# Moving the gate's scale-and-add for all but the last two chunks from GpSimd to VectorE, and reordering the VectorE step around it

A Trainium2 kernel in raw Bass, reviewed for correctness before it was run.

## The reference

~~~python
import numpy as np
import jax
import jax.numpy as jnp
def _softmax(x, axis=-1):
    return jax.nn.softmax(x, axis=axis)
def _gelu(x):
    return jax.nn.gelu(x, approximate=True)
def _silu(x):
    return jax.nn.silu(x)
def _sigmoid(x):
    return jax.nn.sigmoid(x)
def _layernorm(x, axis=-1, eps=1e-05):
    m = jnp.mean(x, axis=axis, keepdims=True)
    v = jnp.var(x, axis=axis, keepdims=True)
    return (x - m) / jnp.sqrt(v + eps)
def _scatter_add(tgt, idx, src, axis=0):
    return tgt.at[idx].add(src)
def _segment_sum(src, seg, n):
    return jax.ops.segment_sum(src, seg, n)
kernel_name = 'mk_recurrent_d1_jaxref_r2_4894c2'
def setup_inputs(seed: int=0):
    np.random.seed(seed)
    _w = jnp.asarray
    def _L0_attn_setup():
        import jax, jax.numpy as jnp
        import numpy as np
        LN_EPS = 1e-05
        key = jax.random.key(seed)
        ks = jax.random.split(key, 5)
        B, S, E, H = (4, 512, 512, 16)
        sd = E ** (-0.5)
        return {'x': jax.random.normal(ks[0], (B, S, E), jnp.float32), 'Wq': jax.random.normal(ks[1], (E, E), jnp.float32) * sd, 'Wk': jax.random.normal(ks[2], (E, E), jnp.float32) * sd, 'Wv': jax.random.normal(ks[3], (E, E), jnp.float32) * sd, 'bias_table': jax.random.normal(ks[4], (2 * S - 1, H), jnp.float32) * 0.02, 'ln_gamma': jnp.ones((E,), jnp.float32), 'ln_beta': jnp.zeros((E,), jnp.float32)}
    _L0_attn_in = _L0_attn_setup()
    def _L0_ffn_setup():
        import jax, jax.numpy as jnp
        import numpy as np
        import math
        BETA = 0.9
        THRESHOLD = 1.0
        NUM_STEPS = 5
        ALPHA = 2.0
        @jax.custom_vjp
        def spike_fn(u):
            return (u > 0).astype(u.dtype)
        def _spike_fwd(u):
            return (spike_fn(u), u)
        def _spike_bwd(u, g):
            s = jnp.pi / 2.0 * ALPHA * u
            return (g * (ALPHA / 2.0) / (1.0 + s * s),)
        spike_fn.defvjp(_spike_fwd, _spike_bwd)
        key = jax.random.key(seed)
        k1, k2, k3 = jax.random.split(key, 3)
        n_embd = 512
        x = jax.random.normal(k1, (4, 1024, n_embd), dtype=jnp.float32)
        W_fc = jax.random.normal(k2, (4 * n_embd, n_embd), dtype=jnp.float32) / math.sqrt(n_embd)
        W_proj = jax.random.normal(k3, (n_embd, 4 * n_embd), dtype=jnp.float32) / math.sqrt(4 * n_embd)
        return {'x': x, 'W_fc': W_fc, 'W_proj': W_proj}
    _L0_ffn_in = _L0_ffn_setup()
    _d = {'L0_attn_x': _L0_attn_in['x'], 'L0_attn_Wq': _L0_attn_in['Wq'], 'L0_attn_Wk': _L0_attn_in['Wk'], 'L0_attn_Wv': _L0_attn_in['Wv'], 'L0_attn_bias_table': _L0_attn_in['bias_table'], 'L0_attn_ln_gamma': _L0_attn_in['ln_gamma'], 'L0_attn_ln_beta': _L0_attn_in['ln_beta'], 'L0_ffn_W_fc': _L0_ffn_in['W_fc'], 'L0_ffn_W_proj': _L0_ffn_in['W_proj']}
    _x0 = _d['L0_attn_x']
    _d['L0_attn_x'] = jax.random.normal(jax.random.fold_in(jax.random.key(seed), 1), (8, 1024, 512), dtype=_x0.dtype)
    del _x0
    return _d
def reference(L0_attn_x, L0_attn_Wq, L0_attn_Wk, L0_attn_Wv, L0_attn_bias_table, L0_attn_ln_gamma, L0_attn_ln_beta, L0_ffn_W_fc, L0_ffn_W_proj):
    def _L0_attn_ref(x, Wq, Wk, Wv, bias_table, ln_gamma, ln_beta):
        import jax, jax.numpy as jnp
        import numpy as np
        LN_EPS = 1e-05
        B, S, E = x.shape
        H = bias_table.shape[1]
        d = E // H
        scale = E ** (-0.5)
        q = (x @ Wq.T).reshape(B, S, H, d).transpose(0, 2, 1, 3)
        k = (x @ Wk.T).reshape(B, S, H, d).transpose(0, 2, 1, 3)
        v = (x @ Wv.T).reshape(B, S, H, d).transpose(0, 2, 1, 3)
        attn = jax.nn.softmax(jnp.einsum('bhsd,bhtd->bhst', q, k) * scale, axis=-1)
        rel_idx = jnp.arange(S)[:, None] - jnp.arange(S)[None, :] + (S - 1)
        rel_bias = bias_table[rel_idx].transpose(2, 0, 1)
        attn = attn + rel_bias[None]
        out = jnp.einsum('bhst,bhtd->bhsd', attn, v)
        out = out.transpose(0, 2, 1, 3).reshape(B, S, E)
        mu = out.mean(-1, keepdims=True)
        var = out.var(-1, keepdims=True)
        out = (out - mu) * jax.lax.rsqrt(var + LN_EPS) * ln_gamma + ln_beta
        return out
    def _L0_ffn_ref(x, W_fc, W_proj):
        import jax, jax.numpy as jnp
        import numpy as np
        import math
        BETA = 0.9
        THRESHOLD = 1.0
        NUM_STEPS = 5
        ALPHA = 2.0
        @jax.custom_vjp
        def spike_fn(u):
            return (u > 0).astype(u.dtype)
        def _spike_fwd(u):
            return (spike_fn(u), u)
        def _spike_bwd(u, g):
            s = jnp.pi / 2.0 * ALPHA * u
            return (g * (ALPHA / 2.0) / (1.0 + s * s),)
        spike_fn.defvjp(_spike_fwd, _spike_bwd)
        h = jnp.square(jax.nn.relu(jnp.einsum('bsd,fd->bsf', x, W_fc)))
        y = jnp.einsum('bsf,df->bsd', h, W_proj)
        def step(mem, _):
            reset = jax.lax.stop_gradient(spike_fn(mem - THRESHOLD))
            mem_new = BETA * mem + y - reset * THRESHOLD
            spk = spike_fn(mem_new - THRESHOLD)
            return (mem_new, spk)
        mem0 = jnp.zeros_like(y)
        _, spks = jax.lax.scan(step, mem0, None, length=NUM_STEPS)
        return jnp.sum(spks, axis=0) / NUM_STEPS
    x = L0_attn_x
    xn = _layernorm(x, axis=-1)
    s = _L0_attn_ref(xn, L0_attn_Wq, L0_attn_Wk, L0_attn_Wv, L0_attn_bias_table, L0_attn_ln_gamma, L0_attn_ln_beta)
    g = _silu(_L0_ffn_ref(xn, L0_ffn_W_fc, L0_ffn_W_proj))
    x = x + s * g
    return x
_drawn_inputs = setup_inputs
def setup_inputs(seed=0):
    import zlib
    import numpy as np
    out = dict(_drawn_inputs(seed))
    spreads = {'L0_attn_ln_gamma': (1.0, 0.2), 'L0_attn_ln_beta': (0.0, 0.1)}
    factors = {'L0_attn_Wq': 6.036, 'L0_attn_Wk': 5.863}
    for name, (base, spread) in spreads.items():
        noise = np.random.default_rng([zlib.crc32(name.encode()), seed]).standard_normal(out[name].shape)
        drawn = base * np.exp(spread * noise) if base else spread * noise
        out[name] = jnp.asarray(drawn.astype(out[name].dtype))
    for name, factor in factors.items():
        out[name] = (out[name] * factor).astype(out[name].dtype)
    return out
~~~

## The kernel before

This version passed the check below.

Parts that the change does not touch are left out, as marked.

~~~python
import math
from contextlib import ExitStack
import numpy as np
import concourse.bass as bass
from concourse import mybir
ALU = mybir.AluOpType
ACT = mybir.ActivationFunctionType
F32 = mybir.dt.float32
F16 = mybir.dt.float16
BF16 = mybir.dt.bfloat16
I32 = mybir.dt.int32
AX = mybir.AxisListType.X
P = 128
BANK = 512
LN_EPS = 1e-5
STEPS = 5
BETA = 0.9
EXPONENT = 0x7F800000
EXP_LN_SET = 6
EB = 4
FB = 16
TERMS = ((0, 0), (0, 1), (1, 0))
# ... lines 23 to 48 left out
class SpikingGate:
    def __init__(self, nc, ctx, d):
        self.nc, self.d = nc, d
        sem = lambda name: ctx.enter_context(nc.semaphore(name))
        sb = lambda name, shape: ctx.enter_context(nc.sbuf_tensor(name, shape, F32))
# ... lines 54 to 56 left out
        self.gamma_beta = sb("gamma_beta", [P, 2, 512])
        self.gamma, self.beta = self.gamma_beta[:, 0, :], self.gamma_beta[:, 1, :]
        self.y, self.spikes = self.recurrence_or_probs[:, 1], self.recurrence_or_probs[:, 2]
        self.product = self.spikes
        self.thresholds = spike_thresholds()
        self.further = gate_steps()
        self.gate = self.gate_or_tokens[:, 0:4]
        self.last_y = self.gate
        self.base = self.x_or_gate
        self.xT_first = self.gate_or_tokens[:, 4:12].rearrange("p a n -> p (a n)").bitcast(F16).rearrange(
            "p (a k s) -> p a k s", a=2, k=EB)
        self.y_ready = sem("y_ready")
        self.counted = sem("counted")
        self.gated = sem("gated")
        self.sig_done = sem("sig_done")
        self.norm_loaded = sem("norm_loaded")
        self.base_loaded = sem("base_loaded")
        self.multiplied = sem("multiplied")
        self.last_counted = sem("last_counted")
        self.gate_stored = sem("gate_stored")
    def load_base(self, eng, c):
        wait(eng, self.gate_stored, c * 32)
        eng.dma_start(self.base[:], self.d["x"].rearrange("(c t p) e -> c p t e", p=P, t=4)[c]).then_inc(self.base_loaded, 16)
    def multiply(self, c, t):
        pool, gate, product, done = self.nc.gpsimd, self.gate[:, t, :], self.product[:, t, :], (c * 4 + t) * 3
        if t == 0:
            pool.wait_ge(self.norm_loaded, 32)
            pool.wait_ge(self.base_loaded, c * 16 + 16)
        pool.wait_ge(self.gated, c * 4 + t + 1)
        self.nc.gpsimd.tensor_tensor(product, gate, self.beta, ALU.mult).then_inc(self.multiplied, 1)
        pool.wait_ge(self.multiplied, done + 1)
        self.nc.gpsimd.tensor_tensor(self.base[:, t, :], self.base[:, t, :], product, ALU.add).then_inc(self.multiplied, 1)
        pool.wait_ge(self.multiplied, done + 2)
        self.nc.gpsimd.tensor_tensor(gate, gate, self.gamma, ALU.mult).then_inc(self.multiplied, 1)
        pool.wait_ge(self.multiplied, done + 3)
    def last_step(self, n, gate):
        pool, NC = self.nc.gpsimd, self.d["x"].shape[0] // 512
        if n < 36:
            t, i, adds = n // 9, (n % 9 + 1) // 2, n % 9 and n % 9 % 2 == 0
            spare = self.last_y[:, 0, :] if t == 3 else gate[:, t + 1, :]
            if n == 0:
                pool.wait_ge(self.y_ready, NC * 4)
            if adds:
                self.nc.gpsimd.tensor_tensor(gate[:, t, :], gate[:, t, :], spare, ALU.add).then_inc(self.last_counted, 1)
            else:
                self.nc.gpsimd.tensor_scalar(spare if i else gate[:, t, :], self.last_y[:, t, :], self.thresholds[i],
                                             self.further[i], ALU.is_ge, ALU.mult).then_inc(self.last_counted, 1)
            pool.wait_ge(self.last_counted, n + 1)
        else:
            t, m = (n - 36) // 3, (n - 36) % 3
            if n == 36:
                pool.wait_ge(self.base_loaded, NC * 16)
            if m == 0:
                op = self.nc.gpsimd.tensor_tensor(self.last_y[:, t, :], gate[:, t, :], self.beta, ALU.mult)
            elif m == 1:
                op = self.nc.gpsimd.tensor_tensor(self.base[:, t, :], self.base[:, t, :], self.last_y[:, t, :], ALU.add)
            else:
                op = self.nc.gpsimd.tensor_tensor(gate[:, t, :], gate[:, t, :], self.gamma, ALU.mult)
            op.then_inc(self.multiplied, 1)
            pool.wait_ge(self.multiplied, (NC - 1) * 12 + n - 35)
    def store(self, eng, c, gate=None):
        eng.wait_ge(self.multiplied, c * 12 + 12)
        for name, tiles in (("gate", self.gate if gate is None else gate), ("base", self.base[:])):
            eng.dma_start(self.d[name].rearrange("(c t p) e -> c p t e", p=P, t=4)[c], tiles).then_inc(self.gate_stored, 16)
    def count_spikes(self, c, t, i):
        dve, y, spikes = self.nc.vector, self.y[:, t, :], self.spikes[:, t, :]
        if i == 0:
            dve.wait_ge(self.y_ready, c * 4 + t + 1)
            wait(dve, self.multiplied, c * 12)
            op = self.nc.vector.tensor_scalar(spikes, y, self.thresholds[0], None, ALU.is_ge)
        else:
            dve.wait_ge(self.counted, c * 20 + t * STEPS + i)
            op = self.nc.vector.scalar_tensor_tensor(spikes, y, self.thresholds[i], spikes, ALU.is_ge, ALU.add)
        op.then_inc(self.counted, 1)
    def gate_tile(self, c, t):
        dve, gate = self.nc.vector, self.gate[:, t, :]
        dve.wait_ge(self.sig_done, c * 12 + t * 3 + 3)
        self.nc.vector.scalar_tensor_tensor(gate, self.spikes[:, t, :], 1.0 / STEPS, gate,
                                            ALU.mult, ALU.mult).then_inc(self.gated, 1)
    def sigmoid(self, c, t, i):
        act, gate = self.nc.scalar, self.gate[:, t, :]
        if i == 0:
            act.wait_ge(self.counted, c * 20 + t * STEPS + STEPS)
            if t == 0:
                wait(act, self.gate_stored, c * 32)
            op = self.nc.scalar.activation(gate, self.spikes[:, t, :], ACT.Exp, scale=-1.0 / STEPS)
        else:
            act.wait_ge(self.sig_done, c * 12 + t * 3 + i)
            if i == 1:
                op = self.nc.scalar.activation(gate, gate, ACT.Ln, bias=1.0)
            else:
                op = self.nc.scalar.activation(gate, gate, ACT.Exp, scale=-1.0)
        op.then_inc(self.sig_done, 1)
HEADS = 16
HD = 32
HG = 4
S = 1024
TB = S // P
SLOT_STEPS = 16
SCALE = 512.0 ** -0.5
TW = S
TABLE_COLS = S - 1 + P
ROWS = 3 * HD
TILE_LAG = 3
WEIGH_LAG = 3
TURN_AT = {6: (1, 0), 7: (1, 2), 13: (2, 0), 14: (2, 2)}
FIRST_TILES = 2 * (SLOT_STEPS - TILE_LAG)
FIRST_QK_MID = {14 * 8 + 6: 1}
FIRST_QK_END = {14 * 8 + 5: 0, 14 * 8 + 6: 2, 14 * 8 + 7: 3}
SQUARE_AT = {14: (0, 0), 15: (1, 0), 16: (2, 0)}
QKV_AT = {22: 0, 23: 1, 30: 2}
QKV_LO_AT = {23: 0, 30: 1, 31: 2}
TURNS_AT = ({4: (0, 1), 5: (2, 3)}, {3: (0, 1), 4: (2, 3)})
TURNS_LO_AT = ({5: (0, 1), 6: (2, 3)}, {4: (0, 1), 5: (2, 3)})
GATES_AT = ({4: (0,), 5: (1,), 6: (2,)}, {4: (0,), 6: (1, 2)}, {4: (0,), 5: (1,), 6: (2,)})
class FirstGroup:
    def __init__(self, nc, ctx):
        self.nc = nc
        sem = lambda name: ctx.enter_context(nc.semaphore(name))
        shared = ctx.enter_context(nc.sbuf_tensor("x_or_queries", [P, 3, 4, 512], F32))
        half = lambda i: shared[:, i].rearrange("p a n -> p (a n)").bitcast(F16)
        self.x_in, self.xn = shared[:, 0], shared[:, 1]
        self.xn_part = half(2).rearrange("p (a t n) -> p a t n", a=2, t=4)
        self.turns = shared[:, 0].rearrange("p a n -> p (a n)").rearrange("p (j t n) -> p j t n", j=4, t=2)
        self.turn_part = half(1).rearrange("p (a j t n) -> p a j t n", a=2, j=4, t=2)
        self.nat = half(0).rearrange("p (w a s) -> p w a s", w=2, a=2)
        self.qst = half(1).rearrange("p (j s) -> p j s", j=HG)
        self.kst = half(2).rearrange("p (j s) -> p j s", j=HG)
        self.ones_set = sem("first_ones_set")
        self.qk_ps = sem("qk_ps")
        self.qk_hi = sem("qk_hi")
        self.qk_read = sem("qk_read")
        self.stacked = [sem(f"stacked{j}") for j in range(HG)]
        self.nmax = ctx.enter_context(nc.sbuf_tensor("nmax", [P, 2, HG, TB], F32))
        self.den = ctx.enter_context(nc.sbuf_tensor("den", [P, 2, HG, TB], F32))
        self.lnd = ctx.enter_context(nc.sbuf_tensor("lnd", [P, 2, HG, 4], F32))
        self.sub = ctx.enter_context(nc.sbuf_tensor("sub", [P, 3, HG, 4], F32))
        self.unit = ctx.enter_context(nc.sbuf_tensor("unit", [P, HG, 4], F32))
        self.subT = ctx.enter_context(nc.sbuf_tensor("subT", [P, 2, 4, HG, HD], F16))
        self.sub_rows = ctx.enter_context(nc.sbuf_tensor("sub_rows", [P, 2, 512], F16))
# ... lines 197 to 211 left out
    def subtracted(self, pool, G, par, half):
# ... lines 213 to 215 left out
        wait(pool, self.rows_ps, n - 1)
        wait(pool, step, base)
        columns = lambda r: self.subT[:, half, :, :, r].rearrange("p q j -> p j q")
        self.nc.gpsimd.tensor_tensor(sub[:, 0], self.nmax[:, par, :, half * 4:half * 4 + 4], self.lnd[:, half],
                                     ALU.subtract).then_inc(step, 1)
        for r in range(2):
            pool.wait_ge(step, base + 2 * r + 1)
            self.nc.gpsimd.tensor_tensor(columns(r), sub[:, r], self.unit[:], ALU.mult).then_inc(step, 1)
            pool.wait_ge(step, base + 2 * r + 2)
            self.nc.gpsimd.tensor_tensor(sub[:, r + 1], sub[:, r], columns(r), ALU.subtract).then_inc(step, 1)
        pool.wait_ge(step, base + 5)
        self.nc.gpsimd.tensor_tensor(columns(2), sub[:, 2], self.unit[:], ALU.mult).then_inc(step, 1)
    def ln_sums(self, act, G, par, half):
# ... lines 229 to 251 left out
PAIRS = FB // 2
HALF = 256
RINGW = 3
PRODUCTS = 7
FROM_A12, FROM_S2, FROM_S3, FROM_S1, FROM_S4, FROM_A22 = 1, 2, 3, 4, 5, 6
TURN_3, TURN_2, TURN_1, TURN_4 = 0, 1, 2, 3
BY_TENSOR = 2
def feed_forward(nc, d, w, spiking, first, NC):
    TURNED = 2 * EB * 16
    LAST = NC * PAIRS - 1
    with ExitStack() as ctx:
        sb = lambda name, shape, dt: ctx.enter_context(nc.sbuf_tensor(name, shape, dt))
        pt = lambda name, shape, dt: ctx.enter_context(nc.psum_tensor(name, shape, dt))
        sem = lambda name: ctx.enter_context(nc.semaphore(name))
# ... lines 266 to 372 left out
        SCALE_FC, SCALE_PR, SCALE_Q, SCALE_K, SCALE_V = 12, 13, 14, 15, 16
        FC, PROJ, QKV = 0, 1, 2
        STEPS_OF = (3, 4, 6)
# ... lines 376 to 406 left out
        def _(sp):
# ... lines 408 to 411 left out
            def turn(c, par):
                wait(sp, multiplied, (c - 1) * PAIRS * PRODUCTS)
                wait(sp, xt_stored, (c - 1) * 32)
                def block(part, t, k):
                    sp.dma_start(xnT[:, par, part, k, t * P:(t + 1) * P], xn_part[:, part, t, k * P:(k + 1) * P],
                                 transpose=True).then_inc(xt_turned[((1, 3), (2, 0))[t // 2][k // 2]], 16)
                if c <= BY_TENSOR:
                    for part, done in ((0, xn_hi), (1, xn_lo)):
                        for t in range(4):
                            sp.wait_ge(done, (c - 1) * 4 + t + 1)
                            for k in range(EB):
                                block(part, t, k)
# ... lines 424 to 432 left out
            def chunk(c, par):
# ... lines 434 to 446 left out
                if c == 1:
                    sp.wait_ge(fc_lo, PAIRS * 4)
                    for dst, name in ((spiking.gamma, "gamma"), (spiking.beta, "beta")):
                        sp.dma_start(dst, bass.AP(tensor=d[name].tensor, offset=0, ap=[[0, P], [1, 512]])).then_inc(norm_loaded, 16)
                    sp.wait_ge(pr_lo, FB)
                if c >= 1:
# ... lines 453 to 468 left out
                if c + 1 == BY_TENSOR:
                    sp.wait_ge(turn_lo, BY_TENSOR * 4)
                    load_x(BY_TENSOR + 1)
                if c == 0:
# ... lines 473 to 502 left out
        def _(pool):
            def sum_quarters(p):
# ... lines 505 to 508 left out
                a11, a12, a21, a22 = quarter(p, 0, 0), quarter(p, 0, 1), quarter(p, 1, 0), quarter(p, 1, 1)
                nc.gpsimd.tensor_tensor(s1, a21, a22, ALU.add).then_inc(fc_summed, 1)
                pool.wait_ge(fc_summed, p * 4 + 1)
                nc.gpsimd.tensor_tensor(s2, s1, a11, ALU.subtract).then_inc(fc_summed, 1)
# ... lines 513 to 515 left out
            def make_turns(c):
# ... lines 517 to 519 left out
                pool.wait_ge(turns_made, c * 4 + 1)
                nc.gpsimd.tensor_tensor(turns[:, TURN_2], turns[:, TURN_3], b11, ALU.add).then_inc(turns_made, 1)
                nc.gpsimd.tensor_tensor(turns[:, TURN_1], b12, b11, ALU.subtract).then_inc(turns_made, 1)
                pool.wait_ge(turns_made, c * 4 + 3)
                nc.gpsimd.tensor_tensor(turns[:, TURN_4], b21, turns[:, TURN_2], ALU.subtract).then_inc(turns_made, 1)
            def join_quarter(c, q, done):
                if done == 0:
                    pool.wait_ge(xn_hi, c * 4)
                    pool.wait_ge(xn_lo, c * 4)
                pool.wait_ge(xt_turned[q], c * TURNED)
                nc.gpsimd.tensor_tensor(xn[:, q, :].rearrange("p (k s) -> p k s", k=2), natural(c % 2, 0, q), natural(c % 2, 1, q),
                                        ALU.add).then_inc(sum_made, 1)
            def turned_sum(c, q, a, b, op, done):
                pool.wait_ge(sum_made, (c - 1 - BY_TENSOR) * 8 + done)
                nc.gpsimd.tensor_tensor(xn[:, q, :], xn[:, a, :], xn[:, b, :], op).then_inc(sum_made, 1)
            nc.gpsimd.memset(ident[:], 0.0).then_inc(ident_step, 1)
            pool.wait_ge(ident_step, 1)
            nc.gpsimd.affine_select(out=ident[:], in_=ident[:], compare_op=ALU.not_equal, fill=1.0,
                                    base=0, pattern=[[-1, P]], channel_multiplier=1).then_inc(ident_step, 1)
            pool.wait_ge(ident_step, 2)
            nc.gpsimd.tensor_copy(w["identh"][:], ident[:]).then_inc(ident_step, 1)
            pool.wait_ge(ident_step, 3)
            first.set_constants(pool)
            sum_quarters(0)
            make_turns(0)
            for p in range(1, 5):
                sum_quarters(p)
            make_turns(1)
            for p in range(5, PAIRS):
                sum_quarters(p)
            for c in range(1, BY_TENSOR):
                make_turns(c + 1)
                for t in range(4):
                    spiking.multiply(c - 1, t)
            for c in range(BY_TENSOR, NC - 1):
                join_quarter(c + 1, 2, 0)
                join_quarter(c + 1, 0, 1)
                turned_sum(c + 1, 0, 0, 2, ALU.subtract, 2)
                spiking.multiply(c - 1, 0)
                join_quarter(c + 1, 1, 3)
                turned_sum(c + 1, 2, 2, 1, ALU.subtract, 4)
                turned_sum(c + 1, 1, 0, 1, ALU.add, 5)
                join_quarter(c + 1, 3, 6)
                turned_sum(c + 1, 3, 3, 1, ALU.subtract, 7)
                for t in range(1, 4):
                    spiking.multiply(c - 1, t)
            wait_turned(pool, NC - 1)
            nc.gpsimd.memset(first.kst[ROWS:ROWS + SUBTRACTED], 1.0).then_inc(first.ones_set, 1)
            pool.wait_ge(first.ones_set, 1)
            for t in range(4):
                spiking.multiply(NC - 2, t)
                if t == 0:
                    first.subtracted(pool, 0, 0, 0)
        @block.tensor
        def _(pe):
            last_read = [None, None]
            def take_bank(i):
                if last_read[i]:
                    pe.wait_ge(*last_read[i])
            def turn_quarter(c, j):
                take_bank(j % 2)
                pe.wait_ge(turn_hi, (c - 1) * 4 + j + 1)
                pe.wait_ge(turn_lo, (c - 1) * 4 + j + 1)
                for part in range(2):
                    for k in range(2):
                        for t in range(2):
                            at = part * BANK + k * HALF + t * P
                            last = nc.tensor.transpose(turned_bank(j)[:, at:at + P], turn_part[:, part, j, t, k * P:(k + 1) * P],
                                                       w["identh"][:])
                last.then_inc(xs_ps, 1)
                last_read[j % 2] = (xs_copied, (c - 1) * 8 + j * 2 + 2)
            def column_sums(n):
# ... lines 592 to 603 left out
                for c in range(4):
                    part = square_of(n)[:, c * BANK:(c + 1) * BANK]
                    if n < 4:
                        last = nc.tensor.matmul(ps_y[:, n, :], ones[:], part, start=(c == 0), stop=(c == 3))
                    elif n < 8:
                        last = nc.tensor.matmul(ps_t[:, 0, :], ones[:], part, start=(n == 4 and c == 0), stop=(n == 7 and c == 3))
                    else:
# ... lines 611 to 619 left out
            def transpose_turn(j):
# ... lines 621 to 626 left out
                last.then_inc(xs_ps, 1)
            def product(n, i):
                c, p = n // PAIRS, n % PAIRS
                par = c % 2
# ... lines 631 to 665 left out
                for k in range(2):
                    for a, b in TERMS:
# ... lines 668 to 673 left out
                        m += 1
                last.then_inc(multiplied, 1)
            def proj(nf, t):
                if nf < 0:
# ... lines 678 to 779 left out
        def _(act):
# ... lines 781 to 795 left out
            def quarters_hi(p, m):
                if m == 0:
                    act.wait_ge(scale_step[FC], STEPS_OF[FC])
                    if p >= RINGW:
                        act.wait_ge(multiplied, (p - RINGW + 1) * PRODUCTS)
                        act.wait_ge(fc_stored[p % RINGW], p // RINGW * 16)
                if m == 2:
# ... lines 803 to 807 left out
            def load_quarters(n):
# ... lines 809 to 811 left out
                if n < PAIRS + RINGW:
                    act.wait_ge(fc_stored[s], made_in(s) * 16)
                act.wait_ge(multiplied, (n - RINGW + 1) * PRODUCTS)
                nc.scalar.dma_start(w["fc"][:, s].rearrange("p i a k n -> p (i a k n)"), d["fc_made"][source]).then_inc(fc_loaded[s], 16)
            def projection_hi(f):
# ... lines 817 to 841 left out
            def turned_hi(c, j):
# ... lines 843 to 847 left out
                else:
                    if j == 0:
                        act.wait_ge(multiplied, (c - 1) * PAIRS * PRODUCTS)
                    act.wait_ge(sum_made, (c - 1 - BY_TENSOR) * 8 + (3, 6, 6, 8)[j])
                    nc.scalar.activation(xnS[c % 2][:, 0, j].rearrange("p k s -> p (k s)"), xn[:, j, :], ACT.Copy).then_inc(turn_hi, 1)
            def copy_turned(c, j):
                if j == 0:
                    wait(act, multiplied, (c - 1) * PAIRS * PRODUCTS)
                    if c == 1:
                        act.wait_ge(fc_lo, 8)
# ... lines 858 to 902 left out
            def snapshot(n, i):
                act.wait_ge(multiplied, n * PRODUCTS + (1, 3, 5)[i])
                if n:
                    act.wait_ge(combined, (n - 1) * 3 + (1, 3, 2)[i])
                nc.scalar.activation(snap[:, i, :], sum_a, ACT.Copy).then_inc(snapped, 1)
            def take_sum(n):
                act.wait_ge(multiplied, n * PRODUCTS + 6)
                wait(act, sq_done, 2 * n - 1)
                nc.scalar.activation(u12, sum_a, ACT.Copy).then_inc(snapped, 1)
# ... lines 912 to 1049 left out
        def _(dve):
# ... lines 1051 to 1055 left out
            def at_least(which, columns):
                dve.wait_ge(normed[which], len(columns))
                for c in columns:
                    nc.vector.tensor_scalar(norms[:, c:c + 1], norms[:, c:c + 1], 1e-18, None, ALU.max).then_inc(normed[which], 1)
            def powers_of_two(which, first, count, roots):
                step = scale_step[which]
                dve.wait_ge(rooted[which], roots)
                nc.vector.tensor_scalar(work[:, first:first + count].bitcast(I32), work[:, first - 4:first - 4 + count].bitcast(I32),
                                        EXPONENT, None, ALU.bitwise_and).then_inc(step, 1)
                dve.wait_ge(step, 1)
                nc.vector.reciprocal(work[:, first + 9:first + 9 + count], work[:, first:first + count]).then_inc(step, 1)
            def quarters_lo(p, m):
                dve.wait_ge(fc_hi, p * 4 + m + 1)
# ... lines 1069 to 1118 left out
            def variances(c):
# ... lines 1120 to 1125 left out
                wait(dve, newton, c * 4)
                nc.vector.tensor_scalar(rs[:, 0, :], mv[:, :, 1], LN_EPS, None, ALU.add).then_inc(stat_ready, 1)
            def refine(c):
                dve.wait_ge(rstd_guess, c + 1)
# ... lines 1130 to 1132 left out
                dve.wait_ge(newton, c * 4 + 2)
                nc.vector.tensor_scalar(rs[:, 5, :], rs[:, 4, :], -0.5, 1.5, ALU.mult, ALU.add).then_inc(newton, 1)
                dve.wait_ge(newton, c * 4 + 3)
                nc.vector.tensor_tensor(rs[:, 6, :], rs[:, 5, :], rs[:, 2, :], ALU.mult).then_inc(newton, 1)
# ... lines 1137 to 1156 left out
            def part_lo(c, t):
# ... lines 1158 to 1160 left out
                nc.vector.tensor_tensor(xn_part[:, 1, t, :], xn[:, t, :], xn_part[:, 0, t, :], ALU.subtract).then_inc(xn_lo, 1)
            def turned_lo(c, j):
                dve.wait_ge(turn_hi, (c - 1) * 4 + j + 1)
                if c <= BY_TENSOR:
# ... lines 1165 to 1174 left out
            def first_max(n, s):
# ... lines 1176 to 1180 left out
                if i == 0:
                    dve.wait_ge(multiplied, (NC - 1) * PAIRS * PRODUCTS)
                    dve.wait_ge(xt_stored, (NC - 1) * 32)
                wait(dve, first.sum_done, i - 1)
                nc.vector.tensor_scalar(s_first[:, i % 2, :], ps_t[:].rearrange("p a n -> p (a n)"), -1.0, None, ALU.mult, ALU.min,
                                        accum_out=first.nmax[:, 0, j, st:st + 1]).then_inc(first.max_done, 1)
            def first_rows_read():
                first.take_rows(dve, ps_t[:, 0, :], 0, 0)
            def hid_lo(nf):
                if nf < 0:
                    return
                f = nf % FB
                dve.wait_ge(hi_done, nf + 1)
                nc.vector.tensor_tensor(hid_part[:, f % 4, 1, :], hid[:, f % 2, :], hid_part[:, f % 4, 0, :],
                                        ALU.subtract).then_inc(lo_done, 1)
            def combine(n, i):
                out, bank, m = ((u11, sum_b, 0), (u22, sum_c, 2), (u21, sum_c, 1))[i]
                dve.wait_ge(multiplied, n * PRODUCTS + (2, 4, 7)[i])
                dve.wait_ge(snapped, n * 4 + (1, 3, 2)[i])
                wait(dve, sq_done, 2 * n - (i == 0))
                nc.vector.tensor_tensor(out, bank, snap[:, m, :], ALU.add).then_inc(combined, 1)
            def count(n, q):
                c, p = n // PAIRS, n % PAIRS
                if c == 0 or not 2 <= p < 6:
                    return
                spiking.count_spikes(c - 1, p - 2, q)
            def step(n):
                c, p = n // PAIRS, n % PAIRS
                ahead = c < NC - 1
                begun, refined, split = prepared(n, 0), prepared(n, 1), (prepared(n, 2), prepared(n, 3))
                whole = split[0] if split[0] and split[0] > BY_TENSOR else None
                split = [part if part and part <= BY_TENSOR else None for part in split]
                summing = BY_TENSOR <= c < NC - 1
                first_max(n - 1, 3)
                if begun:
                    statistics(begun, 0)
                count(n, 0)
                if split[1]:
                    part_lo(split[1], 2)
                if c and p == 7:
                    spiking.gate_tile(c - 1, 3)
                combine(n, 0)
                hid_lo(2 * n - 2)
                first_max(n, 0)
                if 1 <= n <= PAIRS:
                    projection_lo(2 * n - 2)
                    projection_lo(2 * n - 1)
                if n in QKV_LO_AT:
                    qkv_lo(QKV_LO_AT[n], 0)
                if whole:
                    part_lo(whole, 0)
                if summing and p == 6:
                    turned_lo(c + 1, 0)
                if begun:
                    for t in range(1, 4):
                        statistics(begun, t)
                if refined:
                    refine(refined)
                    normalise(refined, 0)
                    normalise(refined, 1)
                count(n, 1)
                if split[0]:
                    part_lo(split[0], 0)
                if whole:
                    part_lo(whole, 1)
                if split[1]:
                    part_lo(split[1], 3)
                if c and p in GATES_AT[ahead * min(c, 2)]:
                    for t in GATES_AT[ahead * min(c, 2)][p]:
                        spiking.gate_tile(c - 1, t)
                count(n, 2)
                if n in QKV_LO_AT:
                    qkv_lo(QKV_LO_AT[n], 1)
                hid_lo(2 * n - 1)
                first_max(n, 1)
                if n in QKV_LO_AT:
                    qkv_lo(QKV_LO_AT[n], 2)
                if n < PAIRS - 1:
                    quarters_lo(n + 1, 0)
                if refined:
                    normalise(refined, 2)
                if whole:
                    part_lo(whole, 2)
                if summing and p in (6, 7):
                    turned_lo(c + 1, 1 if p == 6 else 3)
                count(n, 3)
                combine(n, 1)
                if begun:
                    variances(begun)
                if n < PAIRS - 1:
                    for m in range(1, 4):
                        quarters_lo(n + 1, m)
                if refined:
                    normalise(refined, 3)
                count(n, 4)
                if split[0]:
                    part_lo(split[0], 1)
                if whole:
                    part_lo(whole, 3)
                if c < BY_TENSOR and p in TURNS_LO_AT[c]:
                    for j in TURNS_LO_AT[c][p]:
                        turned_lo(c + 1, j)
                if summing and p == 6:
                    turned_lo(c + 1, 2)
                if n in QKV_LO_AT:
                    qkv_lo(QKV_LO_AT[n], 3)
                if n in FIRST_QK_MID:
                    first_qk_lo(FIRST_QK_MID[n])
                if n == 2 * PAIRS + 1:
                    for m in range(2):
                        dve.wait_ge(summed, 9 + m)
                        largest(QKV, *((4, ps_t[:, 1, :]), (5, ps_t[:, 0, :]))[m])
                if n == 2 * PAIRS + 2:
                    dve.wait_ge(summed, 11)
                    largest(QKV, 2, ps_t[:, 1, :])
                    scale_qkv()
                if n == 2 * PAIRS + 4:
                    spread_qkv()
                first_max(n, 2)
                combine(n, 2)
                if n == 0:
                    scale_proj()
# ... lines 1303 to 1330 left out
SUBTRACTED = 3
VALUES = {0: (0, 0), 2: (0, 1), 4: (1, 0), 6: (1, 1)}
QUERY_KEYS = {12: (0, 0), 14: (0, 1), 16: (1, 0), 18: (1, 1), 20: (2, 0), 22: (2, 1), 24: (3, 0), 26: (3, 1)}
SUM_VALUES, ROWS_1, ROWS_0, OUT_1, OUT_0 = 8, 10, 27, 28, 30
LAST_OUT_1, LAST_OUT_0, LAST_STATISTICS = 20, 23, {24: 0, 25: 1, 26: 2, 27: 3}
ADDED_LATE = 3
STATISTICS = {0: 0, 1: 1, 2: 2, 3: 3}
ROUNDS, NEWTON, HALF_EXPONENT = 3, {19: 0, 20: 1, 21: 2}, 1.8352578702531598e-20
NORMALISE = ({21: 0, 23: 1}, {19: 2, 21: 3})
LAST_NORMALISE = {1: 2, 3: 3}
LAST_GATE = {(-1, 1): range(0, 9), (0, 11): range(9, 12), (0, 12): range(12, 15), (1, 9): range(15, 18), (1, 10): range(18, 21),
             (1, 11): range(21, 24), (1, 12): range(24, 27), (2, 9): range(27, 30), (2, 10): range(30, 33), (2, 11): range(33, 36),
             (2, 12): range(36, 39), (3, 9): range(39, 42), (3, 10): range(42, 45), (3, 11): range(45, 48)}
CONSTS = 1 + TB - 1
FIRST_VALUES = {h: (h // 4, h // 2 % 2, h % 2) for h in range(8)}
LOG_0 = 11
PROBS = 4
RING = 3
AHEAD = 2 * (SLOT_STEPS - TILE_LAG)
def attention(nc, d, w, spiking, first, NB):
    NG = 4 * NB
    NC = 2 * NB
    with ExitStack() as ctx:
        sb = lambda name, shape, dt: ctx.enter_context(nc.sbuf_tensor(name, shape, dt))
        pt = lambda name, shape, dt: ctx.enter_context(nc.psum_tensor(name, shape, dt))
        sem = lambda name: ctx.enter_context(nc.semaphore(name))
# ... lines 1357 to 1458 left out
        LAST_TILE = NG * 32 - 1 - AHEAD
# ... lines 1460 to 1698 left out
        def _(act):
# ... lines 1700 to 1732 left out
            def slot(b, hg):
                s = Slot(b, hg)
                for k in range(SLOT_STEPS):
                    if s.g == 0 and k == 0:
                        act.wait_ge(spiking.gated, (NC - 1) * 4)
                        act.wait_ge(spiking.multiplied, (NC - 1) * 12)
                    if s.main:
                        exp_pair(s, k, 0)
# ... lines 1741 to 1759 left out
        def _(dve):
# ... lines 1761 to 1777 left out
            def copy_acc(g, par, half):
# ... lines 1779 to 1781 left out
                nc.vector.tensor_tensor(outT[:, half, :].rearrange("p (q n) -> p q n", q=4),
                                        acc[:].rearrange("p (q n) -> p q n", q=4),
                                        prefix[:, par, half * 4:half * 4 + 4].unsqueeze(2).broadcast_to([P, 4, P]),
                                        ALU.add).then_inc(acc_read, 1)
            def take_qk(g, u):
                n = g * 4 + 8 + u
# ... lines 1788 to 1813 left out
            def finish_statistics(F, t):
# ... lines 1815 to 1818 left out
                if t == 3:
# ... lines 1820 to 1823 left out
                    dve.wait_ge(fin_stat, F * 9 + 8)
                    nc.vector.tensor_scalar(frs[:, half, 0, :], fmv[:, half, :, 1], LN_EPS, None, ALU.add).then_inc(fin_stat, 1)
            def newton_by_bits(F, m):
                half = F % 2
# ... lines 1828 to 1836 left out
                else:
                    dve.wait_ge(fin_newton, done)
                nc.vector.scalar_tensor_tensor(step, guess, -0.5, variance, ALU.mult, ALU.mult).then_inc(fin_newton, 1)
                dve.wait_ge(fin_newton, done + 1)
                nc.vector.tensor_tensor(step, step, guess, ALU.mult).then_inc(fin_newton, 1)
                dve.wait_ge(fin_newton, done + 2)
                nc.vector.scalar_tensor_tensor(frs[:, half, 6, :] if m == ROUNDS - 1 else guess, step, 1.5, guess,
                                               ALU.add, ALU.mult).then_inc(fin_newton, 1)
            def newton(F):
                half = F % 2
                done = (2 * NB - 2) * ROUNDS * 3 + half * 4
                dve.wait_ge(fin_guess, half + 1)
                nc.vector.tensor_tensor(frs[:, half, 3, :], frs[:, half, 2, :], frs[:, half, 2, :], ALU.mult).then_inc(fin_newton, 1)
                dve.wait_ge(fin_newton, done + 1)
                nc.vector.tensor_tensor(frs[:, half, 4, :], frs[:, half, 3, :], frs[:, half, 0, :], ALU.mult).then_inc(fin_newton, 1)
                dve.wait_ge(fin_newton, done + 2)
                nc.vector.tensor_scalar(frs[:, half, 5, :], frs[:, half, 4, :], -0.5, 1.5, ALU.mult, ALU.add).then_inc(fin_newton, 1)
                dve.wait_ge(fin_newton, done + 3)
                nc.vector.tensor_tensor(frs[:, half, 6, :], frs[:, half, 5, :], frs[:, half, 2, :], ALU.mult).then_inc(fin_newton, 1)
                dve.wait_ge(fin_newton, done + 4)
            def add_late(k):
                width, par = bias_width(k), (HG - 1) % 2
# ... lines 1859 to 1865 left out
                tile = prob[:, k % PROBS, :, :width]
                nc.vector.tensor_tensor(tile, tile, toep[:, par, :, at:at + width], ALU.add).then_inc(late_biased, 1)
            def finish_normalise(F, t):
                half, n = F % 2, F * 4 + t
# ... lines 1870 to 1881 left out
                nc.vector.scalar_tensor_tensor(row, row, frs[:, half, 6, t:t + 1], base,
                                               ALU.mult, ALU.add).then_inc(fin_norm, 1)
            def take_misc(b, hg, s, h):
                if h == SUM_VALUES and s.main:
# ... lines 1886 to 1938 left out
        def _(pool):
            def add_bias(b, hg, k):
# ... lines 1941 to 1947 left out
                tile = prob[:, k % PROBS, :, :width]
                nc.gpsimd.tensor_tensor(tile, tile, toep[:, par, :, at:at + width], ALU.add).then_inc(biased, 1)
            def slot(b, hg):
                s = Slot(b, hg)
# ... lines 1952 to 1967 left out
def attention_gated_by_spikes(nc, x, fcT, prT, qT, kT, vT, tableT, gamma, beta, out):
    tokens = x.shape[0]
    xnT = nc.dram_tensor("xnT", [tokens // 512, 2, EB * P, 512], F16).ap()
    fc_made = nc.dram_tensor("fc_made", [PAIRS, P, PRODUCTS * 2 * 2 * P], F16).ap()
    gate = nc.dram_tensor("gate", [tokens, EB * P], F32).ap()
    base = nc.dram_tensor("base", [tokens, EB * P], F32).ap()
    table_ext = nc.dram_tensor("table_ext", [tableT.shape[0], TABLE_COLS], F32).ap()
    table_rows = nc.dram_tensor("table_rows", [tableT.shape[0], P, TABLE_COLS], F32).ap()
    d = dict(x=x, fcT=fcT, prT=prT, qT=qT, kT=kT, vT=vT, tableT=tableT, gamma=gamma, beta=beta,
             table_ext=table_ext, table_rows=table_rows, xnT=xnT, fc_made=fc_made, gate=gate, base=base, out=out)
    with ExitStack() as ctx:
        sb = lambda name, shape, dt: ctx.enter_context(nc.sbuf_tensor(name, shape, dt))
# ... lines 1980 to 1985 left out
        with ExitStack() as stage:
            w["fc"] = stage.enter_context(nc.sbuf_tensor("w_fc", [P, RINGW, PRODUCTS, 2, 2, P], F16))
            w["pr"] = stage.enter_context(nc.sbuf_tensor("w_pr", [P, 2, FB, 512], F16))
            feed_forward(nc, d, w, spiking, first, tokens // 512)
        attention(nc, d, w, spiking, first, tokens // S)
def kernel(**inputs):
# ... lines 1992 to 2008 left out
    for name, a in laid_out.items():
        a = _np.ascontiguousarray(a)
        arrays[name] = a
        args.append(nc.dram_tensor(name, a.shape, _mybir.dt.from_np(a.dtype), kind="ExternalInput").ap())
    tokens, width = laid_out["in_x"].shape
    args.append(nc.dram_tensor("result", (tokens, width), _mybir.dt.float32, kind="ExternalOutput").ap())
# ... lines 2015 to 2018 left out
~~~

## The change

The three elementwise operations per token tile that turn a gate into `gate*gamma` and `base + gate*beta` leave the GpSimd queue for chunks 0 to NC-3. GpSimd can then run its joins and turned sums without waiting for gates. `multiply_part` issues one operation at a time on VectorE, and `MULTIPLY_AT` spreads the twelve operations of a chunk over steps 5 to 8. To make room, one `turned_lo` moves to the middle of the next step, and the third spike count and `combine(n, 1)` change places inside the step. GpSimd keeps chunk NC-2 and the final chunk, with a new wait on its own last sums.

~~~diff
--- before.py
+++ after.py
@@ -88,8 +88,22 @@
         self.nc.gpsimd.tensor_tensor(self.base[:, t, :], self.base[:, t, :], product, ALU.add).then_inc(self.multiplied, 1)
         pool.wait_ge(self.multiplied, done + 2)
         self.nc.gpsimd.tensor_tensor(gate, gate, self.gamma, ALU.mult).then_inc(self.multiplied, 1)
         pool.wait_ge(self.multiplied, done + 3)
+    def multiply_part(self, c, t, m):
+        dve, gate, product, done = self.nc.vector, self.gate[:, t, :], self.product[:, t, :], (c * 4 + t) * 3
+        if m == 0:
+            if t == 0:
+                dve.wait_ge(self.norm_loaded, 32)
+                dve.wait_ge(self.base_loaded, c * 16 + 16)
+            dve.wait_ge(self.gated, c * 4 + t + 1)
+            op = self.nc.vector.tensor_tensor(product, gate, self.beta, ALU.mult)
+        elif m == 1:
+            dve.wait_ge(self.multiplied, done + 1)
+            op = self.nc.vector.tensor_tensor(self.base[:, t, :], self.base[:, t, :], product, ALU.add)
+        else:
+            op = self.nc.vector.tensor_tensor(gate, gate, self.gamma, ALU.mult)
+        op.then_inc(self.multiplied, 1)
     def last_step(self, n, gate):
         pool, NC = self.nc.gpsimd, self.d["x"].shape[0] // 512
         if n < 36:
             t, i, adds = n // 9, (n % 9 + 1) // 2, n % 9 and n % 9 % 2 == 0
@@ -166,9 +180,13 @@
 SQUARE_AT = {14: (0, 0), 15: (1, 0), 16: (2, 0)}
 QKV_AT = {22: 0, 23: 1, 30: 2}
 QKV_LO_AT = {23: 0, 30: 1, 31: 2}
 TURNS_AT = ({4: (0, 1), 5: (2, 3)}, {3: (0, 1), 4: (2, 3)})
-TURNS_LO_AT = ({5: (0, 1), 6: (2, 3)}, {4: (0, 1), 5: (2, 3)})
+TURNS_LO_MID = ({6: 1}, {5: 1})
+TURNS_LO_LATE = ({5: (0,), 6: (2, 3)}, {4: (0,), 5: (2, 3)})
+MULTIPLY_AT = ({6: ((0, 1),), 7: ((1, 2),), 8: ((2, 2),)},
+               {6: ((0, 2),), 7: ((2, 0),), 8: ((3, 0),)},
+               {5: ((0, 0),), 6: ((1, 0), (1, 1)), 7: ((2, 1),), 8: ((3, 1), (3, 2))})
 GATES_AT = ({4: (0,), 5: (1,), 6: (2,)}, {4: (0,), 6: (1, 2)}, {4: (0,), 5: (1,), 6: (2,)})
 class FirstGroup:
     def __init__(self, nc, ctx):
         self.nc = nc
@@ -548,23 +566,19 @@
             for p in range(5, PAIRS):
                 sum_quarters(p)
             for c in range(1, BY_TENSOR):
                 make_turns(c + 1)
-                for t in range(4):
-                    spiking.multiply(c - 1, t)
             for c in range(BY_TENSOR, NC - 1):
                 join_quarter(c + 1, 2, 0)
                 join_quarter(c + 1, 0, 1)
                 turned_sum(c + 1, 0, 0, 2, ALU.subtract, 2)
-                spiking.multiply(c - 1, 0)
                 join_quarter(c + 1, 1, 3)
                 turned_sum(c + 1, 2, 2, 1, ALU.subtract, 4)
                 turned_sum(c + 1, 1, 0, 1, ALU.add, 5)
                 join_quarter(c + 1, 3, 6)
                 turned_sum(c + 1, 3, 3, 1, ALU.subtract, 7)
-                for t in range(1, 4):
-                    spiking.multiply(c - 1, t)
             wait_turned(pool, NC - 1)
+            pool.wait_ge(sum_made, (NC - 1 - BY_TENSOR) * 8)
             nc.gpsimd.memset(first.kst[ROWS:ROWS + SUBTRACTED], 1.0).then_inc(first.ones_set, 1)
             pool.wait_ge(first.ones_set, 1)
             for t in range(4):
                 spiking.multiply(NC - 2, t)
@@ -1203,8 +1217,13 @@
                 c, p = n // PAIRS, n % PAIRS
                 if c == 0 or not 2 <= p < 6:
                     return
                 spiking.count_spikes(c - 1, p - 2, q)
+            def multiply(n, place):
+                c, p = (n // PAIRS, n % PAIRS) if n % PAIRS else (n // PAIRS - 1, PAIRS)
+                if 0 < c < NC - 1:
+                    for t, m in MULTIPLY_AT[place].get(p, ()):
+                        spiking.multiply_part(c - 1, t, m)
             def step(n):
                 c, p = n // PAIRS, n % PAIRS
                 ahead = c < NC - 1
                 begun, refined, split = prepared(n, 0), prepared(n, 1), (prepared(n, 2), prepared(n, 3))
@@ -1218,8 +1237,9 @@
                 if split[1]:
                     part_lo(split[1], 2)
                 if c and p == 7:
                     spiking.gate_tile(c - 1, 3)
+                multiply(n, 0)
                 combine(n, 0)
                 hid_lo(2 * n - 2)
                 first_max(n, 0)
                 if 1 <= n <= PAIRS:
@@ -1237,8 +1257,11 @@
                 if refined:
                     refine(refined)
                     normalise(refined, 0)
                     normalise(refined, 1)
+                if c < BY_TENSOR and p in TURNS_LO_MID[c > 0]:
+                    turned_lo(c + 1, TURNS_LO_MID[c > 0][p])
+                multiply(n, 1)
                 count(n, 1)
                 if split[0]:
                     part_lo(split[0], 0)
                 if whole:
@@ -1247,9 +1270,8 @@
                     part_lo(split[1], 3)
                 if c and p in GATES_AT[ahead * min(c, 2)]:
                     for t in GATES_AT[ahead * min(c, 2)][p]:
                         spiking.gate_tile(c - 1, t)
-                count(n, 2)
                 if n in QKV_LO_AT:
                     qkv_lo(QKV_LO_AT[n], 1)
                 hid_lo(2 * n - 1)
                 first_max(n, 1)
@@ -1258,28 +1280,30 @@
                 if n < PAIRS - 1:
                     quarters_lo(n + 1, 0)
                 if refined:
                     normalise(refined, 2)
+                combine(n, 1)
                 if whole:
                     part_lo(whole, 2)
                 if summing and p in (6, 7):
                     turned_lo(c + 1, 1 if p == 6 else 3)
+                count(n, 2)
                 count(n, 3)
-                combine(n, 1)
                 if begun:
                     variances(begun)
                 if n < PAIRS - 1:
                     for m in range(1, 4):
                         quarters_lo(n + 1, m)
                 if refined:
                     normalise(refined, 3)
+                multiply(n, 2)
                 count(n, 4)
                 if split[0]:
                     part_lo(split[0], 1)
                 if whole:
                     part_lo(whole, 3)
-                if c < BY_TENSOR and p in TURNS_LO_AT[c]:
-                    for j in TURNS_LO_AT[c][p]:
+                if c < BY_TENSOR and p in TURNS_LO_LATE[c > 0]:
+                    for j in TURNS_LO_LATE[c > 0][p]:
                         turned_lo(c + 1, j)
                 if summing and p == 6:
                     turned_lo(c + 1, 2)
                 if n in QKV_LO_AT:
~~~

## The check

The check is the build for the chip, then a run in the instruction-level simulator with its race detector on. The run must end, and the outputs must be finite and agree with the reference within bounds. The ways it can end:

A. it passes
B. a data race: two accesses to the same memory (SBUF, PSUM or DRAM) that nothing orders, a PSUM bank conflict among them
C. a semaphore race: a wait that different increments can meet, or an increment or clear that is not ordered with a wait and can change what the wait sees
D. deadlock or hang: instructions wait on each other for ever, whether the build finds the cycle, the simulator stops, or the run times out
E. NaN or inf turns up in an output or on the way
F. wrong values: finite, but they differ from the reference by more than the check allows
G. a read of memory that was never written or still holds another tile's data, or an access out of bounds
H. the build refuses the kernel: no space, an operand or instruction that the hardware rules do not allow, or a check of the builder such as low-precision accumulation
I. the chip stops the program with an error

## The review, before the run

Shapes: 8192 tokens give NC = 16, with PAIRS = 8 and BY_TENSOR = 2.

**Coverage and counts of `multiplied`.**
- `multiply(n, place)` maps n % 8 == 0 to p = 8 of the previous chunk and requires `0 < c < NC - 1`. So c runs 1..14 and VectorE handles gate chunks 0..13.
- GpSimd handles chunk 14 with `spiking.multiply(NC - 2, t)`. `last_step` handles chunk 15.
- The sequence by step and place is (0,0) | (0,1) (0,2) (1,0) (1,1) | (1,2) (2,0) (2,1) | (2,2) (3,0) (3,1) (3,2). All twelve appear once, in order.
- VectorE therefore adds 14·12 = 168 and GpSimd adds 12, giving 180. This matches `act.wait_ge(spiking.multiplied, (NC - 1) * 12)`. `last_step` then starts at 181.

**Handover between the two incrementing engines.** GpSimd's first increment follows `gated >= 57`. That gate follows `count_spikes(14, 0, 0)` on VectorE, which waits for 168. No wait can be met by a mixture.

**Operands inside a tile.**
- m = 0 waits for `gated`. `gate_tile` itself waited for all three sigmoid steps, so ScalarE has finished reading `spikes` before `product` overwrites it.
- m = 1 waits for `done + 1`, so it sees the product.
- m = 2 has no wait. It overwrites `gate`, whose only reader since `gate_tile`, m = 0, was already proven complete by m = 1's wait.

**Gates before multiplies.**
- Gate 0 is at p = 4, and (0,0) is at p = 5.
- For c = 1, gates 1 and 2 are both at p = 6, before place 2 where (1,0) stands.
- (2,0) is at p = 7, and gate 3 is at the head of p = 7 before (3,0) at p = 8.
- VectorE never waits for a gate that it issues later.

**Reuse across chunks.**
- `count_spikes` on the next chunk starts at p = 2 and waits for `c * 12`. Place 2 of p = 0 already issued the last of these.
- `store` waits for `c * 12 + 12`, `load_base` for `gate_stored`, and the first sigmoid for `gate_stored`. All are unchanged.

**GpSimd with the multiplies removed.**
- The next `join_quarter(…, 2, 0)` waits for `xn_lo` of the new chunk. That follows VectorE's `turned_lo` of the old chunk, which follows `turn_hi`, and ScalarE waited for sum 8.
- Reuse of `xn` is therefore still ordered.
- The 13 iterations of 8 increments give 104, which equals the new wait `(NC - 1 - BY_TENSOR) * 8`.
- The `kst` memset aliases `xn_part` and may now run earlier. `wait_turned(pool, NC - 1)` still stands between it and the transposes that read `xn_part`.

**Moved operations.**
- Outside VectorE, the visible code waits on `counted` only at the fifth count of a tile, so moving count 2 is harmless.
- The `combine` order 0, 1, 2 is kept.
- `turned_lo` keeps its order j = 0, 1, 2, 3 in both chunks.

**New waits on VectorE.**
- `norm_loaded` is issued by SP after `fc_lo` reaches 32, which happens in chunk 0.
- `base_loaded` is now needed at the end of p = 5. Previously, for c ≥ 2, VectorE needed it indirectly by the middle of p = 6, through `join_quarter(…, 1, 3)`.
- For c = 1, `load_base(0)` must precede SP's `turn_lo` wait for 8, which p = 5 satisfies only after (0,0). The exact line is not shown, but the `c >= 1` block stands before that wait.

**Least trusted place.** It is `TURNS_LO_MID`. TensorE's `TURN_AT` turns quarters 0 and 1 at n = 6 and n = 13. VectorE now makes the low part of quarter 1 inside those same steps, after `combine(n, 0)`. If TensorE asked for quarter 1 before `product(n, 1)`, both engines would wait for ever. Splitting j = 1 from j = 0 suggests the second turn comes later in the step, but the omitted TensorE lines must confirm it. `load_x` placed behind `store` on SP would be a similar cycle.

**Hardware and numerics.** These are plain fp32 `tensor_tensor` operations on SBUF views that use all 128 partitions, so both inputs start in the same quadrant. The arithmetic is the same as before.

Chances: A 0.74, B 0.06, C 0.03, D 0.12, E 0.005, F 0.02, G 0.01, H 0.01, I 0.005.

Forecast: A.

## The result

The version passed the check. It also gave the right result on a Trainium2 chip.

## An earlier try

An earlier version of this change failed with a data race:

~~~text
RaceCondition: Serialization hazard (Pool instruction with Q7 core 6 writing SBUF partitions 96-111 then Pool instruction with Q7 core 0 writing SBUF partitions 96-111): the earlier instruction is Pool instruction #158 and engine Pool is only synchronized with Pool instructions through #157 when the current instruction issues; two Q7 cores both reading, or both writing, the same 16 SBUF partitions at the same time can corrupt data and hang the Pool engine (seen on trn2 hardware). Make the Pool engine wait for the earlier instruction's completion before it issues the current one.
Earlier instruction:
I-1208 :  PL TensorTensor wait:S[sum_made]>=103 out=[dt.float32@x_or_queries_set+3584:[[6144, 128], [1, 512]]] in=[dt.float32@x_or_queries_set+3584:[[6144, 128], [1, 512]], dt.float32@x_or_queries_set+2560:[[6144, 128], [1, 512]]] op=AluOpType.subtract  update:S[sum_made]++1
Current instruction:
I-1213 :  PL Memset wait:S[xt_turned3]>=1920 out=[dt.float16@x_or_queries_set+1187840:[[12288, 3], [1, 4096]]] mode=Const constant=15360  update:S[first_ones_set]++1
~~~

From that version to this one:

~~~diff
--- before.py
+++ after.py
@@ -571,18 +571,19 @@
                 join_quarter(c + 1, 2, 0)
                 join_quarter(c + 1, 0, 1)
                 turned_sum(c + 1, 0, 0, 2, ALU.subtract, 2)
                 join_quarter(c + 1, 1, 3)
                 turned_sum(c + 1, 2, 2, 1, ALU.subtract, 4)
                 turned_sum(c + 1, 1, 0, 1, ALU.add, 5)
                 join_quarter(c + 1, 3, 6)
                 turned_sum(c + 1, 3, 3, 1, ALU.subtract, 7)
             wait_turned(pool, NC - 1)
+            pool.wait_ge(sum_made, (NC - 1 - BY_TENSOR) * 8)
             nc.gpsimd.memset(first.kst[ROWS:ROWS + SUBTRACTED], 1.0).then_inc(first.ones_set, 1)
             pool.wait_ge(first.ones_set, 1)
             for t in range(4):
                 spiking.multiply(NC - 2, t)
                 if t == 0:
                     first.subtracted(pool, 0, 0, 0)
         @block.tensor
         def _(pe):
             last_read = [None, None]
~~~

## Which parts matter

Each of these was run through the same check:

- the change without its part at lines 552 to 558 (from `for t in range(4):`) of the kernel before: failed with a data race ("RaceCondition: Single-core race (core 0) / READ(gate_or_tokens) without proper synchronization with prior op WRITE(gate_or_tokens) which is Pool instruction #57, but this READ is only synchronized with Pool instructions through #54. / Prior Instruction I-982 :  PL TensorTensor wait:S[multiplied]>=2 out=[dt.float32@gate_or_tokens_set:[[6144, 128], [1, 512]]] in=[dt.float32@gate_or_tokens_set:[[6144, 128], [1, 512]], dt.float32@gamma_beta_set:[[1024, 128], [1, 512]]] op=AluOpType.mult  update:S[multiplied]++1")

## Why

Four places carry the risk. Sizes: NC = 16, PAIRS = 8, BY_TENSOR = 2.

**1. The memset after the last GpSimd sum.** The earlier try failed here.
- The earlier instruction waits for `S[sum_made]>=103`. In `for c in range(BY_TENSOR, NC - 1)` the last trip is c = 14, and `turned_sum(c + 1, 3, 3, 1, ALU.subtract, 7)` waits for (15 − 1 − 2)·8 + 7 = 103. So it is that trip's last sum.
- It writes `xn[:, 3, :]`, at offset 3584 of the shared buffer. The memset writes `first.kst[ROWS:ROWS + SUBTRACTED]`, partitions 96 to 98. Its offset is 1187840 = 96·12288 + 8192 half-words, which lies in the third part of the buffer. The bytes are disjoint.
- The conflict is over partitions. The tool has Q7 core 6 write 96-111 for the sum and core 0 write them for the memset.
- In the version before, `spiking.multiply(c - 1, t)` followed the last sum, and each call ended with `pool.wait_ge(self.multiplied, done + 3)`. Removing it removed the ordering. `wait_turned` counts transposes, not this sum.
- The added `pool.wait_ge(sum_made, (NC - 1 - BY_TENSOR) * 8)` waits for 13·8 = 104, the last sum's own increment. It is the only difference from the failing try, so it decides. A wait for 103 would leave that sum uncovered (not run).
- The Trainium skill, page "GPSIMD Engine Reference", says the same in general: consecutive Pool instructions are no barrier between the cores.

**2. One owner per chunk.** `if 0 < c < NC - 1` gives VectorE chunks 0 to 13, and GpSimd keeps chunk 14.
- The counts are 14·12 = 168, then 180. GpSimd's first multiply of chunk 14 needs `gated` 57, which follows a spike count that waited for 168.
- The run that kept lines 552 to 558 left GpSimd multiplying chunk 0, and tile 0 of later chunks, beside VectorE. It failed with a data race on `gate_or_tokens`.
- Its prior write waits for `S[multiplied]>=2`, which is `done + 2` for c = 0, t = 0: GpSimd's `gate * gamma`. With two engines raising `multiplied` for the same tiles, the waits no longer name one operation. The printed message does not name the reader.

**3. Gates before multiplies on VectorE's own queue.** `multiply_part` with m = 0 waits for `gated`, which the same queue raises in `gate_tile`.
- For c = 1 the gates are `{4: (0,), 6: (1, 2)}`. At p = 6 they are issued after place 1 and before place 2, and `(1, 0)` stands in place 2.
- In place 1 of that step, the waiter would come first and its own `gate_tile` later, so VectorE would hang (not run).

**4. Inside a tile.** `dve.wait_ge(self.multiplied, done + 1)` before m = 1 orders the product. It also shows that the read of `gate` by m = 0 has ended. So m = 2 needs no wait of its own to overwrite `gate`.

The evidence does not test the other moves singly: the split of `TURNS_LO_AT`, the later `count(n, 2)` and the earlier `combine(n, 1)`. The passing run covers them only together. TensorE's waits on `turn_lo` are printed in `turn_quarter`, but the lines that place its calls in the step are left out above.

## On a chip

This version also gave the right result on a Trainium2 chip, so nothing about its values stays open for that run. A simulator pass does not settle what the move costs or gains in time: the Trainium skill, page "SBUF — State Buffer", says a VectorE instruction with two SBUF inputs contends with a GpSimd instruction that reads SBUF, and no timing is shown. The tool says of the Q7 hazard "seen on trn2 hardware", but no chip run of the earlier try is shown.

## The review in hindsight

The forecast was right. Its count of `multiplied` over both engines, 168 + 12 = 180, holds. So do the handover through `gated` and `count_spikes`, and the check that every gate precedes its multiply on VectorE.

There is one real flaw. The review counted the new wait, "13 iterations of 8 increments give 104, which equals the new wait", but did not say what it protects. The next bullet discusses the memset only as an alias of `xn_part` and names `wait_turned` as what orders it after the transposes, which is right but does not cover the last sum. The earlier try kept `wait_turned` and failed at that memset.

The code allowed the reason to be found. `ROWS` is 96, so the memset covers three partitions from 96. The last `turned_sum` writes all 128 partitions. The removed `spiking.multiply` calls held the only GpSimd self-waits shown between it and the memset. The general rule about Q7 cores was available. That core 0 takes a memset starting at partition 96 comes from the tool message.

The least trust went to `TURNS_LO_MID`, and the largest single failing chance, 0.12 of 0.26, to deadlock. Both failing runs shown were data races around GpSimd. The review said openly that the TensorE lines it needed were left out.

## What to carry to other kernels

When work leaves GpSimd's queue, list the waits that left with it and ask which later GpSimd instruction relied on them. Two GpSimd instructions that write disjoint bytes of the same 16 partitions, over different partition ranges, may need a wait on the earlier one's completion, as the earlier try showed. When an operation that raises a shared semaphore moves to another engine, remove the old issue for every trip that moves, count each engine's increments and check what orders one engine's after the other's: the run that kept part of the old loop raced at once.
